# A change to a kernel

A Trainium2 kernel in raw Bass. Each change is traced through the code before it is run; then its result is given, and at the end why.

## The inputs

The reference program's inputs, by name, type and shape:

~~~text
L0_attn_x: float32 [1, 2048, 128]
L0_attn_W_in: float32 [128, 288]
L0_attn_w_conv: float32 [4, 1, 288]
L0_attn_b_conv: float32 [288]
L0_attn_theta: float32 [1, 1, 32, 4, 4]
L0_attn_decay_slopes: float32 [28]
L0_attn_anchor_slopes: float32 [4]
L0_attn_score_scale: float32 [32]
L0_attn_deriv_logits: float32 [3]
L0_attn_norm_scale: float32 [32]
L0_attn_W_re: float32 [16, 4]
L0_attn_W_im: float32 [16, 4]
L0_attn_W_out: float32 [128, 128]
L0_ffn_router_w: float32 [64, 128]
L0_ffn_correction_bias: float32 [64]
L0_ffn_up_w: float32 [64, 128, 64]
L0_ffn_down_w: float32 [64, 64, 128]
L0_ffn_shared_up_w: float32 [128, 256]
L0_ffn_shared_down_w: float32 [256, 128]
L0_c: float32 [1, 128]
L0_wmod: float32 [128, 768]
L1_attn_Wqa: float32 [128, 64]
L1_attn_Wqb: float32 [64, 128]
L1_attn_Wkva: float32 [128, 32]
L1_attn_Wkvb: float32 [32, 64]
L1_attn_Wout: float32 [128, 128]
L1_attn_bout: float32 [128]
L1_ffn_w_router: float32 [128, 8]
L1_ffn_w_gating: float32 [128, 8]
L1_ffn_w_gate: float32 [8, 128, 512]
L1_ffn_w_up: float32 [8, 128, 512]
L1_ffn_w_down: float32 [8, 512, 128]
L1_c: float32 [1, 128]
L1_wmod: float32 [128, 768]
~~~

## The kernel

This version passes the check below. Parts that the changes do not touch are left out, as marked.

~~~python
from contextlib import ExitStack
import concourse.bass as bass
from concourse import mybir
F32 = mybir.dt.float32
BF16 = mybir.dt.bfloat16
F32R = mybir.dt.float32r
ALU = mybir.AluOpType
ACT = mybir.ActivationFunctionType
AX_X = mybir.AxisListType.X
P = 128
T = 2048
D = 128
NT = T // P
CW = 512
NC = T // CW
TPC = CW // P
K0, H0, M0 = 32, 4, 4
TAPS = 4
E0, I0, ISH = 64, 64, 256
NG0, GE0, TOPG, TOPK = 8, 8, 4, 8
GP = 4
# ... lines 22 to 29 stand in the diff
QL, KVL = 64, 32
HPG = H1 // G1
PRODUCTS = ((0, 0), (0, 1), (1, 0), (1, 1), (0, 2), (2, 0))
NPART = 3
KROWS = len(PRODUCTS) * HD
# ... lines 35 to 45 left out
def attention_schedule():
    steps = [(n, j) for n in range(NITEM) for j in range(TPC * (n // G1 + 1))]
    first = {}
    for k, (n, _) in enumerate(steps):
        first.setdefault(n, k)
# ... lines 51 to 64 left out
    done = end[1]
# ... lines 66 to 84 left out
def adaln_two_layers(nc, A, out):
    ctx = ExitStack()
    with ctx:
        def sb(name, shape, dt=F32):
            return ctx.enter_context(nc.sbuf_tensor(name, shape, dt))
        def sem(name):
            return ctx.enter_context(nc.semaphore(name))
# ... lines 92 to 96 left out
        ident = sb("ident", [P, P])
        identb = sb("identb", [P, P], BF16)
# ... lines 99 to 127 left out
        PW1 = 22528
# ... lines 129 to 132 left out
        ps = ctx.enter_context(nc.psum_tensor("ps", [P, 8, CW], F32))
        at = [0]
        def take(shape, dt=F32):
            n = 1
            for s in shape:
                n *= s
            words = n if dt != BF16 else (n + 1) // 2
            if at[0] < PW1 < at[0] + words:
                at[0] = PW1
            if at[0] >= PW1:
                v = arena_b[:, at[0] - PW1:at[0] - PW1 + words]
            else:
                v = (parts if dt == F32R else arena_a)[:, at[0]:at[0] + words]
            at[0] += words
            assert at[0] <= (PW1 if dt == F32R else AW), at[0]
            if dt == BF16:
                v = v.bitcast(dt)
            if len(shape) > 1:
                names = "abcd"[:len(shape)]
                v = v.rearrange("p (" + " ".join(names) + ") -> p " + " ".join(names),
                                **{names[i]: shape[i] for i in range(1, len(shape))})
            return v
# ... lines 155 to 161 left out
        tw = take([T])
        pw = take([T])
        gate = take([T])
        yg = xn[:, :, :].rearrange("p n d -> p (n d)")
        den = take([T])
# ... lines 167 to 175 left out
        at[0] = 0
        hid0 = take([NBUF, 2, CW], F32R)
        wsp0 = take([2, 2, 2 * GP * P], F32R)
        hs0 = take([2, T], F32R)
        assert at[0] == PW0
        scores = take([NT, E0])
        sfc = take([NT, E0])
# ... lines 183 to 197 stand in the diff
        VTAIL = AW - NT * G1 * 32
        ETAIL = VTAIL - G1 * 3 * NPART * P // 2
        assert at[0] <= ETAIL, at[0]
        at[0] = ETAIL
        spread = take([G1, 3, NPART, P], BF16)
        vaug = take([NT, G1, 32])
        at[0] = 0
        qst = take([G1, NC, 2, CW], BF16)
        kst = take([G1, T], BF16)
# ... lines 207 to 209 left out
        assert at[0] <= PW1
        at[0] = PW1
        otok = xn
        ropec = take([T])
        ropes = take([T])
# ... lines 215 to 224 left out
        assert at[0] <= ETAIL, at[0]
        at[0] = 0
        hs1 = take([2, T], F32R)
        hcw = take([2, 2, T], F32R)
        wsp1 = take([2, 2, 3 * F1], F32R)
        hid1 = take([NBUF, 2, CW], F32R)
        assert at[0] == PW1
        cwT = take([T])
        cwb = take([2, T])
        hcf = take([NC, CW])
        silg = take([2, CW])
        prod1 = take([NBUF, CW])
        lg = take([NT, 2 * E1])
        ex = take([NT, 2 * E1])
        cw = take([NT, E1])
# ... lines 240 to 245 stand in the diff
        ld_a = sem("ld_a")
        ld_const = sem("ld_const")
        ld_small = sem("ld_small")
        ld_b = sem("ld_b")
        ld_c = sem("ld_c")
        ld_sel = sem("ld_sel")
# ... lines 252 to 303 left out
        sig_ready = sem("sig_ready")
        sh_up = sem("sh_up")
        sh_hid = sem("sh_hid")
        sh_down = sem("sh_down")
# ... lines 308 to 321 stand in the diff
        hs_lo = [sem(f"hs{l}_lo") for l in range(2)]
        moe_down = sem("moe_down")
        y0_ready = sem("y0_ready")
        y0_tr = sem("y0_tr")
# ... lines 326 to 380 left out
        ORDER = [x for part in SLOTS for x in part] + LAST_SLOTS
# ... lines 382 to 388 left out
        HALF = GP * NC
        MU = 2 * GP * NC
        assert MU == 2 * FT * NC
        N_IT0 = NLOAD // 2
        N_IT1 = E1 // 2
        def up0(slot, part, pair):
            return wsp0[:, slot, part, pair * P:(pair + 1) * P]
        def down0(slot, part, pair):
# ... lines 397 to 404 stand in the diff
            return range(TPC * c, TPC * c + TPC)
        def chunk(c):
            return slice(c * CW, (c + 1) * CW)
        col = {n: i for i, n in enumerate(
# ... lines 409 to 424 left out
        def _(sp):
            sp.dma_start(tc("c0"), A["L0_c"].rearrange("a (p b) -> (a p) b", b=1)).then_inc(ld_mod, 16)
            sp.dma_start(tc("c1"), A["L1_c"].rearrange("a (p b) -> (a p) b", b=1)).then_inc(ld_mod, 16)
            sp.dma_start(wmod[:, 0, :], A["L0_wmod"]).then_inc(ld_mod, 16)
            sp.dma_start(wmod[:, 1, :], A["L1_wmod"]).then_inc(ld_mod, 16)
            x_v = A["L0_attn_x"].rearrange("a (n p) d -> p (a n) d", p=P)
# ... lines 431 to 433 left out
            sp.dma_start(ident[:, :], A["ident"]).then_inc(ld_const, 16)
            sp.dma_start(blk[:, :], A["blk"]).then_inc(ld_const, 16)
            sp.dma_start(win, A["L0_attn_W_in"]).then_inc(ld_a, 16)
# ... lines 437 to 439 left out
            sp.dma_start(tw, A["dist"]).then_inc(ld_a, 16)
# ... lines 441 to 452 left out
            sp.dma_start(theta_c, A["L0_attn_theta"].rearrange("a b k h m -> (a b k h) m")).then_inc(ld_small, 16)
            sp.dma_start(dlog, A["L0_attn_deriv_logits"].rearrange("(a n) -> a n", a=1).broadcast_to([P, 3]))\
              .then_inc(ld_small, 16)
            for i, name in enumerate(("L0_attn_W_re", "L0_attn_W_im")):
                w = A[name].rearrange("(h m) j -> h (m j)", m=M0)
                sp.dma_start(wrows[:, i].rearrange("p m j -> p (m j)"),
                             w.unsqueeze(0).broadcast_to([K0, H0, M0 * H0])).then_inc(ld_small, 16)
            for i in range(2):
                n_v = A["L0_attn_norm_scale"].rearrange("(i h m) -> i h m", i=2, m=M0)[i]
                sp.dma_start(nscale[:, i, :],
                             n_v.unsqueeze(0).broadcast_to([K0, H0, M0])).then_inc(ld_small, 16)
            sp.dma_start(wo0[:, :], A["L0_attn_W_out"]).then_inc(ld_b, 16)
            sp.dma_start(rwn[:, :], A["L0_ffn_router_w"]).then_inc(ld_b, 16)
            sp.dma_start(cbias[:, :], A["L0_ffn_correction_bias"].rearrange("(a n) -> a n", a=1).broadcast_to([P, E0]))\
              .then_inc(ld_b, 16)
            up_v = A["L0_ffn_up_w"].rearrange("e d f -> d e f")
            down_v = A["L0_ffn_down_w"].rearrange("(n two) f d -> (two f) n d", two=2)
            def load0(slot, n):
                sp.dma_start(wslot[:, slot, 0:GP * P].rearrange("p (e f) -> p e f", f=I0),
                             up_v[:, bass.ds(2 * GP * n, 2 * GP), :]).then_inc(ld_w0[slot], 16)
                sp.dma_start(wslot[:, slot, GP * P:2 * GP * P].rearrange("p (n d) -> p n d", d=D),
                             down_v[:, bass.ds(GP * n, GP), :]).then_inc(ld_w0[slot], 16)
            for slot in range(2):
                load0(slot, slot)
            for dst, name in ((wqa[:, :], "L1_attn_Wqa"), (wkva[:, :], "L1_attn_Wkva"),
                              (wqb[:, 0, :], "L1_attn_Wqb"), (wkvb[:, :], "L1_attn_Wkvb"),
                              (wo1[:, :], "L1_attn_Wout"), (wr1[:, 0:E1], "L1_ffn_w_router"),
                              (wr1[:, E1:2 * E1], "L1_ffn_w_gating"), (identb[:, :], "identb"),
                              (maskqk[:, :], "maskqk"), (maskkq[:, :], "maskkq")):
                sp.dma_start(dst, A[name]).then_inc(ld_c, 16)
            sp.dma_start(bo1[:, :], A["L1_attn_bout"].rearrange("(a n) -> a n", a=1).broadcast_to([P, D]))\
              .then_inc(ld_c, 16)
            sp.dma_start(onerow[:, :], A["onerow"]).then_inc(ld_c, 16)
            sp.wait_ge(x1_ready, NC)
# ... lines 487 to 499 stand in the diff
                for which in range(2):
                    sp.dma_start(wslot[:, slot, which * F1:(which + 1) * F1],
                                 w1_views[which][bass.ds(e, 1), :, :].rearrange("a p n -> (a p) n"))\
                      .then_inc(ld_w1[slot], 16)
                sp.dma_start(wslot[:, slot, 2 * F1:3 * F1].rearrange("p (n d) -> p n d", d=D),
                             w1_views[2][bass.ds(e, 1), :, :, :].rearrange("a p n d -> (a p) n d"))\
                  .then_inc(ld_w1[slot], 16)
            sp.wait_ge(moe_down, N_IT0 * MU)
            sp.dma_start(ropec, A["ropec"]).then_inc(ld_rope, 16)
            sp.dma_start(ropes, A["ropes"]).then_inc(ld_rope, 16)
            sp.dma_start(ropek, A["ropek"].rearrange("p (a t) -> p a t", a=2)).then_inc(ld_rope, 16)
# ... lines 511 to 527 left out
            with sp.Fori(1, N_IT1) as it:
                for slot in range(2):
                    sp.wait_ge(w1_lo, it * 6 + (3 * slot - 3))
                    load1(slot, it * 2 + slot)
                    sp.wait_ge(hc_prod, it * (2 * NC) + (NC * slot - NC))
                    load_cwb(slot, it * 2 + slot)
# ... lines 534 to 540 left out
        def _(pool):
# ... lines 542 to 548 left out
            swap = wqb[:, 1, :].rearrange("p (n two) -> p n two", two=2)
            plain = wqb[:, 0, :].rearrange("p (n two) -> p n two", two=2)
            kv = wkvb[:, :].rearrange("p (n two kv) -> p n two kv", two=2, kv=2)
            wk0 = wkk[:, 0, :].rearrange("p (n two) -> p n two", two=2)
            wk1 = wkk[:, 1, :].rearrange("p (n two) -> p n two", two=2)
            wv = wkk[:, 2, :].rearrange("p (n two) -> p n two", two=2)
            g.tensor_copy(swap[:, :, 0], plain[:, :, 1]).then_inc(wk_ready, 1)
            g.tensor_copy(swap[:, :, 1], plain[:, :, 0]).then_inc(wk_ready, 1)
            g.tensor_copy(wk0, kv[:, :, :, 0]).then_inc(wk_ready, 1)
# ... lines 558 to 563 stand in the diff
                .then_inc(bias_ready, 1)
        @block.tensor
        def _(pe):
            mm = nc.tensor.matmul
            def norm(i, after=lambda c: None):
                for c in range(NC):
# ... lines 570 to 574 left out
                    for k, t in enumerate(tiles(c)):
                        last = nc.tensor.transpose(ps[:, c % 2, k * P:(k + 1) * P], xn[:, t, :], ident[:, :])
# ... lines 577 to 580 left out
            for l in range(2):
                mm(ps[:, 2, l * P:(l + 1) * P], scb[:, l, :], wmod[:, l, 2 * D:3 * D], start=True, stop=True)
                for n, j in enumerate((0, 1, 3, 4, 5)):
                    last = mm(ps[:, 3, 8 * l + n:8 * l + n + 1], wmod[:, l, j * D:(j + 1) * D],
# ... lines 585 to 587 left out
            def project(bank, grp, c, done):
# ... lines 589 to 591 left out
                last.then_inc(done, 1)
# ... lines 593 to 626 left out
            def out0(c):
# ... lines 628 to 633 left out
                for k, t in enumerate(tiles(c)):
                    last = mm(ps[:, 2 + c % 2, k * P:(k + 1) * P], yg[:, t * P:(t + 1) * P], wo0[:, :],
# ... lines 636 to 638 left out
            nc.tensor.transpose(ps[:, 7, 0:E0], rwn[:, :], ident[0:E0, 0:E0]).then_inc(rw_tr, 1)
# ... lines 640 to 650 left out
            def route0(c):
                pe.wait_ge(ln_h, 1 * NC + c + 1)
                for t in tiles(c):
                    last = mm(ps[:, 4 + t // 8, (t % 8) * E0:(t % 8 + 1) * E0],
                              hT[:, PAD + t * P:PAD + (t + 1) * P], rwT[:, :], start=True, stop=True)
                last.then_inc(lg_mm, 1)
            norm(1, lambda c: route0(c - 1) if c else None)
# ... lines 658 to 664 stand in the diff
                mm(ps[:, n % 2, :], wsh[:, 0, (n // NC) * P:(n // NC + 1) * P], rhs(n % NC),
                   start=True, stop=True).then_inc(sh_up, 1)
            def shared_down(n):
                pe.wait_ge(sh_hid, n + 1)
                if n == 0:
                    pe.wait_ge(sig_ready, 1)
                mm(ps[:, 4 + n % NC, :], wsh[:, 1, (n // NC) * P:(n // NC + 1) * P], hid[:, n % 2, :],
# ... lines 672 to 679 left out
            nc.tensor.transpose(ps[0:QL, 2, 0:P], wqa[:, :], ident[:, :])
            nc.tensor.transpose(ps[0:KVL, 3, 0:P], wkva[:, :], ident[:, :]).then_inc(wt_tr, 1)
            pe.wait_ge(wt_ready, 2)
            pe.wait_ge(wk_ready, 6)
            mm(ps[:, 2, 0:2 * D], wqaT[:, :], wqb.rearrange("p a d -> p (a d)"), start=True, stop=True)
# ... lines 685 to 722 stand in the diff
                three(ps[:, 4 + c, :], lambda i: down0((pair // GP) % 2, i, pair % GP),
# ... lines 724 to 740 stand in the diff
                if c >= 2:
                    pe.wait_ge(x2_ready, c - 1)
                for k in range(TPC):
                    last = nc.tensor.transpose(ps[:, 2 + c % 2, k * P:(k + 1) * P],
                                               yT[:, c * CW + k * P:c * CW + (k + 1) * P], ident[:, :])
                last.then_inc(y0_tr, 1)
            def queries(c):
# ... lines 748 to 753 left out
                mm(ps[:, b, :], wq[:, 0, :], rhs(c), start=True, stop=True)
                mm(ps[:, b + 1, :], wq[:, 1, :], rhs(c), start=True, stop=True).then_inc(q_mm, 1)
            def keys(c):
                pe.wait_ge(ln_h, 2 * NC + c + 1)
                mm(ps[32 * c:32 * c + 32, 6, :], wkv[:, 0, :], rhs(c), start=True, stop=True,
                   tile_position=(0, 32 * c))
                mm(ps[32 * c:32 * c + 32, 7, :], wkv[:, 1, :], rhs(c), start=True, stop=True,
                   tile_position=(0, 32 * c)).then_inc(k_mm, 1)
            def values_all():
                pe.wait_ge(rope_done, 6)
                for t in range(NT):
                    last = mm(ps[:, 4, t * 32:(t + 1) * 32], hT[:, PAD + t * P:PAD + (t + 1) * P], wkv[:, 2, :],
# ... lines 766 to 845 left out
            def sum_scores(s, pair):
# ... lines 847 to 849 left out
                if s >= 1:
                    pe.wait_ge(p2_exp, 2 * s + pair - 1)
                full = off + P if j >= TPC * c else off
                def part(i, lo, hi, stop):
                    r = slice(STRIP * i, STRIP * i + MROWS)
                    return mm(ps[:, 2 + 2 * pair + i, lo:hi], kst[r, g, j * P:(j + 1) * P],
                              qst[r, g, c, pair, lo:hi], start=True, stop=stop)
# ... lines 857 to 937 left out
            def sum1(n0, k, first, last_one):
                e, ft, c = k // (FT * NC), k // NC % FT, k % NC
                pe.wait_ge(ffn_lo, n0 + (k + 1))
                three(ps[:, 4 + c, :], lambda i: w1(e, i, 2, ft), lambda i: hid1[:, k % NBUF, i, :],
                      first, last_one).then_inc(ffn_down, 1)
# ... lines 943 to 971 left out
        def _(act):
            a = nc.scalar.activation
            own = [0]
            def step(ins):
                own[0] += 1
                ins.then_inc(s_a, 1)
            def settle():
                act.wait_ge(s_a, own[0])
            def norm(i, after=lambda c: None):
# ... lines 981 to 983 left out
                for c in range(NC + 1):
                    if c < NC:
                        act.wait_ge(ln_var, i * NC + c + 1)
                        a(sd[:, TPC * c:TPC * c + TPC], mv[:, TPC * c:TPC * c + TPC, 1], ACT.Sqrt).then_inc(ln_sd, 1)
# ... lines 988 to 1004 left out
            def gates(c):
                act.wait_ge(zg_mm, c + 1)
                a(gate[:, chunk(c)], ps[:, 5, :], ACT.Silu, bias=tc("bgate")).then_inc(gate_ready, 1)
            def trig(c):
# ... lines 1009 to 1014 left out
                nc.scalar.activation(nsc_copy, nsc, ACT.Copy).then_inc(trig_ready, 1)
# ... lines 1016 to 1022 left out
            def root(c):
                act.wait_ge(q_ready, c + 1)
                a(ssq, ssq, ACT.Sqrt).then_inc(rt_ready, 1)
# ... lines 1026 to 1041 left out
            for c in range(NC):
                act.wait_ge(zs_lin, c + 1)
                a(pw[:, chunk(c)], pw[:, chunk(c)], ACT.Exp).then_inc(zs_exp, 1)
            gates(0)
            act.wait_ge(rw_tr, 1)
            a(rwT[:, :], ps[:, 7, 0:E0], ACT.Copy).then_inc(rw_ready, 1)
# ... lines 1048 to 1058 left out
            def high0(slot, n, loaded):
                if loaded is not None:
                    act.wait_ge(ld_w0[slot], loaded)
                a(wsp0[:, slot, 0, piece(n)], wslot[:, slot, piece(n)], ACT.Copy).then_inc(w0_hi, 1)
# ... lines 1063 to 1066 left out
            for n in range(NSH * NC):
# ... lines 1068 to 1070 left out
                step(a(relu[:, n % 2, :], ps[:, n % 2, :], ACT.Relu))
                settle()
                a(hid[:, n % 2, :], relu[:, n % 2, :], ACT.Square).then_inc(sh_hid, 1)
            act.wait_ge(wt_tr, 1)
            a(wqaT[:, :], ps[0:QL, 2, 0:P], ACT.Copy).then_inc(wt_ready, 1)
            a(wkvaT[:, :], ps[0:KVL, 3, 0:P], ACT.Copy).then_inc(wt_ready, 1)
            act.wait_ge(wm_mm, 1)
            a(wq.rearrange("p a d -> p (a d)"), ps[:, 2, 0:2 * D], ACT.Copy).then_inc(wm_ready, 1)
# ... lines 1079 to 1113 stand in the diff
                a(yT[:, chunk(c)], ps[:, 4 + c, :], ACT.Copy, scale=modc[:, 0, 4:5]).then_inc(y0_ready, 1)
            def stack_copy(e, bank):
                act.wait_ge(stack_mm, e + 1)
                c, g, kind = STACKS[e]
                if kind:
                    a(qst[:, g, c, kind - 1, :], ps[:, bank, :], ACT.Copy).then_inc(stack_ready, 1)
                else:
                    a(kst[:, g, chunk(c)], ps[:, bank, :], ACT.Identity, bias=onerow[:, :]).then_inc(stack_ready, 1)
# ... lines 1122 to 1133 left out
            a(vaug[:, :, :, 0:HD], ps[:, 4, :].rearrange("p (n g d) -> p n g d", g=G1, d=HD), ACT.Copy)\
                .then_inc(v_ready, 1)
            slots(SLOTS[0][NITEM0:])
            def copy_out(n, steps):
# ... lines 1138 to 1140 left out
                a(oT[:, n % 2, :], ps[:, 6, :], ACT.Copy).then_inc(o_copy, 1)
            scale = float(HD) ** -0.5
            for s, (n, j) in enumerate(STEPS):
# ... lines 1144 to 1146 left out
                for pair in range(2):
                    act.wait_ge(p2_mm, 2 * s + pair + 1)
                    if s >= 2:
                        act.wait_ge(pv_mm, s - 1)
                    a(probs[:, s % 2, 2 * pair:2 * pair + 2, off:CW],
                      ps[:, 2 + 2 * pair:4 + 2 * pair, off:CW], ACT.Exp, scale=scale).then_inc(p2_exp, 1)
# ... lines 1153 to 1157 left out
            def high1(slot, n, loaded):
                if loaded is not None:
                    act.wait_ge(ld_w1[slot], loaded)
                a(wsp1[:, slot, 0, piece(n)], wslot[:, slot, piece(n)], ACT.Copy).then_inc(w1_hi, 1)
# ... lines 1162 to 1165 left out
            def high_stream(slot, c, n):
                act.wait_ge(hc_prod, n + 1)
                a(hcw[:, slot, 0, chunk(c)], hcf[:, c, :], ACT.Copy).then_inc(hc_hi, 1)
# ... lines 1169 to 1171 left out
            def high_hid(n0, k):
                act.wait_ge(ffn_prod, n0 + (k + 1))
                a(hid1[:, k % NBUF, 0, :], prod1[:, k % NBUF, :], ACT.Copy).then_inc(ffn_hi, 1)
# ... lines 1175 to 1191 left out
            a(cwT[0:E1, :].rearrange("p (c t) -> p c t", c=NC), ps[0:E1, 0:4, :], ACT.Copy).then_inc(cwT_ready, 1)
# ... lines 1193 to 1196 left out
            for c in range(NC):
                if c == 0:
                    act.wait_ge(ffn_down, N_IT1 * MU)
                a(y1T[:, chunk(c)], ps[:, 4 + c, :], ACT.Copy, scale=modc[:, 1, 4:5]).then_inc(y1_ready, 1)
        @block.vector
        def _(dve):
            v = nc.vector
            own = [0]
            def step(ins):
                own[0] += 1
                ins.then_inc(s_v, 1)
            def settle():
                dve.wait_ge(s_v, own[0])
            def chain(ins):
                step(ins)
                settle()
# ... lines 1213 to 1235 left out
            for l in range(2):
                v.tensor_copy(scb[:, l, :], tiny[:, 2 + l:3 + l].broadcast_to([P, P])).then_inc(scb_ready, 1)
# ... lines 1238 to 1259 left out
            for grp in range(2):
                cols = slice(grp * D, (grp + 1) * D)
# ... lines 1262 to 1274 left out
            def front(c):
# ... lines 1276 to 1281 left out
                v.tensor_tensor(phi[:, b], ang[:, b], phi[:, b], ALU.subtract).then_inc(phi_ready, 1)
# ... lines 1283 to 1315 left out
            def gated(c):
# ... lines 1317 to 1321 left out
                v.tensor_tensor(yg[:, chunk(c)], ps[:, 6 + c % 2, :], fac[:, 1, :], ALU.mult).then_inc(yg_ready, 1)
            def residual(c, bank, mm_done, done):
                dve.wait_ge(mm_done, c + 1)
                v.tensor_tensor(xt[:, TPC * c:TPC * c + TPC, :].rearrange("p n d -> p (n d)"),
                                ps[:, bank, :],
                                xt[:, TPC * c:TPC * c + TPC, :].rearrange("p n d -> p (n d)"), ALU.add)\
                    .then_inc(done, 1)
# ... lines 1329 to 1339 left out
            chain(v.scalar_tensor_tensor(tc("sp"), tc("lsl"), tc("esl"), tc("rsl"), ALU.mult, ALU.mult))
            chain(v.tensor_tensor(tc("sp"), tc("sp"), tc("zsl"), ALU.add))
            chain(v.scalar_tensor_tensor(tc("sp"), tc("slope"), 0.0, tc("sp"), ALU.max, ALU.add))
# ... lines 1343 to 1357 left out
            for c in range(NC):
                dve.wait_ge(zs_mm, c + 1)
                chain(v.tensor_scalar(pw[:, chunk(c)], ps[:, 2 + c % 2, :], tc("ss"), tc("ssb"), ALU.mult, ALU.add))
                v.tensor_scalar(pw[:, chunk(c)], pw[:, chunk(c)], 20.0, -20.0, ALU.min, ALU.max).then_inc(zs_lin, 1)
            dve.wait_ge(tw_ready, 1)
            for c in range(NC):
                dve.wait_ge(zs_exp, c + 1)
                v.tensor_tensor(pw[:, chunk(c)], pw[:, chunk(c)], tw[:, chunk(c)], ALU.mult).then_inc(pw_ready, 1)
# ... lines 1366 to 1385 left out
            def low_h(l):
                for c in range(NC):
                    dve.wait_ge(ln_h, (2 * l + 1) * NC + c + 1)
                    hs = (hs0, hs1)[l]
                    v.tensor_tensor(hs[:, 1, chunk(c)], hT[:, PAD + c * CW:PAD + (c + 1) * CW],
                                    hs[:, 0, chunk(c)].bitcast(F32), ALU.subtract).then_inc(hs_lo[l], 1)
            def low0(slot, n, count):
                dve.wait_ge(w0_hi, count)
                v.tensor_tensor(wsp0[:, slot, 1, piece(n)], wslot[:, slot, piece(n)],
                                wsp0[:, slot, 0, piece(n)].bitcast(F32), ALU.subtract).then_inc(w0_lo, 1)
# ... lines 1396 to 1422 left out
            settle()
# ... lines 1424 to 1428 left out
            for t in range(NT):
                step(v.max(top8[:, t, :], gs_v[:, t, :]))
            settle()
            chain(v.memset(top8[:, :, TOPG:], BIG))
            for t in range(NT):
                step(v.match_replace(left_v[:, t, :], top8[:, t, :], gs_v[:, t, :], -BIG))
            settle()
            chain(v.tensor_scalar(gm, left, -BIG / 2, None, ALU.is_lt))
            chain(v.tensor_tensor(msk.rearrange("p n (g e) -> p (n g) e", e=GE0), grp, per_group(gm), ALU.mult))
            for t in range(NT):
                step(v.max(top8[:, t, :], msk[:, t, :]))
            settle()
            for t in range(NT):
                step(v.match_replace(b1[:, t, :], top8[:, t, :], msk[:, t, :], -BIG))
            settle()
            chain(v.scalar_tensor_tensor(b2, b1, -BIG / 2, scores, ALU.is_lt, ALU.mult))
# ... lines 1445 to 1503 stand in the diff
            norm(2, added1)
            chain(v.memset(mx, -BIG))
            dve.wait_ge(ld_rope, 48)
            def rope_q(c):
# ... lines 1508 to 1511 left out
                elif c >= 2:
                    dve.wait_ge(split_ready, c - 1)
                v.tensor_tensor(ra[:, b, :], ps[:, bank, :], ropec[:, chunk(c)], ALU.mult).then_inc(rope_done, 1)
                v.tensor_tensor(rb[:, b, :], ps[:, bank + 1, :], ropes[:, chunk(c)], ALU.mult).then_inc(rope_done, 1)
# ... lines 1516 to 1518 left out
            def split(parts3, x):
                chain(v.tensor_copy(parts3[:, 0, :], x))
                chain(v.tensor_tensor(x, x, parts3[:, 0, :], ALU.subtract))
                chain(v.tensor_copy(parts3[:, 1, :], x))
                return v.tensor_tensor(parts3[:, 2, :], x, parts3[:, 1, :], ALU.subtract)
# ... lines 1524 to 1583 left out
            def maxima(n, count):
# ... lines 1585 to 1588 left out
                v.tensor_tensor(nm2[:, 1, :], nmx, nm2[:, 0, :], ALU.subtract).then_inc(nm_ready, 1)
# ... lines 1590 to 1605 left out
            def low1(slot, n, count):
                dve.wait_ge(w1_hi, count)
                v.tensor_tensor(wsp1[:, slot, 1, piece(n)], wslot[:, slot, piece(n)],
                                wsp1[:, slot, 0, piece(n)].bitcast(F32), ALU.subtract).then_inc(w1_lo, 1)
# ... lines 1610 to 1632 left out
            def low_stream(slot, c, n):
                dve.wait_ge(hc_hi, n + 1)
                v.tensor_tensor(hcw[:, slot, 1, chunk(c)], hcf[:, c, :],
                                hcw[:, slot, 0, chunk(c)].bitcast(F32), ALU.subtract).then_inc(hc_lo, 1)
# ... lines 1637 to 1641 left out
            def low_hid(n0, k):
                dve.wait_ge(ffn_hi, n0 + (k + 1))
                v.tensor_tensor(hid1[:, k % NBUF, 1, :], prod1[:, k % NBUF, :],
                                hid1[:, k % NBUF, 0, :].bitcast(F32), ALU.subtract).then_inc(ffn_lo, 1)
# ... lines 1646 to 1684 left out
def _constants():
    import numpy as np
    f32 = np.float32
    def bf16_bits(x):
        return (x.astype(f32).view(np.uint32) >> 16).astype(np.uint16)
    ident = np.eye(P, dtype=f32)
    i = np.arange(P)
    later = (i[None, :] > i[:, None])
    pos = np.arange(T, dtype=f32)
    dist = np.broadcast_to(pos[None, :], (P, T)).copy()
    n_anchor = 4
    dist[0:(K0 - n_anchor) * H0] = (T - 1 - pos)[None, :]
    freq = (1.0 / np.float32(10000.0) ** (np.arange(0, HD, 2, dtype=f32) / f32(HD))).astype(f32)
    ang = (pos[:, None] * freq[None, :]).astype(f32).astype(np.float64)
# ... lines 1699 to 1709 stand in the diff
            for a, (x, y) in enumerate(PRODUCTS):
                for strip in range(2):
                    m = STRIP * strip + a * HD + e
                    for c in range(NC):
                        spread[32 * c + g * HD + e, g, 0, y, m] = 1.0
                    for pair in range(2):
                        spread[(HPG * g + 2 * pair + strip) * HD + e, g, 1 + pair, x, m] = 1.0
    onerow = ((i % STRIP >= KROWS) & (i % STRIP < MROWS)).astype(f32)[:, None]
    ropek = np.stack([x.reshape(P, NC, CW)[0:32].transpose(1, 0, 2).reshape(P, CW) for x in (cos, sin)], 1)
    return {
        "spread": bf16_bits(spread.reshape(P, -1)), "onerow": np.ascontiguousarray(onerow),
        "ropek": np.ascontiguousarray(ropek.reshape(P, -1), dtype=f32),
        "ident": ident, "identb": bf16_bits(ident),
# ... lines 1723 to 1729 stand in the diff
    import concourse.bacc as bacc
    from concourse.bass_utils import run_bass_kernel_spmd
    nc = bacc.Bacc("TRN2", target_bir_lowering=False, num_devices=1)
    arrays, aps = {}, {}
    every = {name: np.ascontiguousarray(inputs[name]) for name in _INS}
    every.update(_constants())
    for name, a in every.items():
        arrays[f"in_{name}"] = a
        aps[name] = nc.dram_tensor(f"in_{name}", a.shape, mybir.dt.from_np(a.dtype), kind="ExternalInput").ap()
        if a.dtype == np.uint16:
            aps[name] = aps[name].bitcast(BF16)
    out = nc.dram_tensor("out_0", (1, T, D), F32, kind="ExternalOutput").ap()
# ... lines 1742 to 1744 left out
~~~

## The check

Each version is built for the chip and then run in the instruction-level simulator with its race detector on. The run must end, and the outputs must be finite and agree with the reference within bounds. A version can fail by a data race, a semaphore race, a deadlock, NaN or inf, wrong values, a read of memory that it has not written, or a refusal by the build. The simulator fills memory that was never written with NaN and refuses most reads of bytes that still belong to an earlier tile.

## Change 1, to the kernel above

~~~diff
--- before.py
+++ after.py
@@ -22,8 +22,8 @@
 NPAIR = E0 // 2
 NLOAD = NPAIR // GP
 NSH = ISH // P
-EH = E0 // 2
-NCB = 3 * EH
+NCBUF = 4
+NCOPY = 4
 LOOK = 3
 NBUF = LOOK + 1
 H1, G1, HD = 16, 4, 8
@@ -183,15 +183,15 @@
         msk = take([NT, E0])
         b1 = take([NT, E0])
         b2 = take([NT, E0])
-        comb3 = take([2, NT, 3, EH], BF16)
-        combT = take([2, T], BF16)
-        sel = take([NPAIR // 2, P], BF16)
+        at[0] = PW1 - NCBUF * T
+        cbw = take([NCBUF, T])
         gsm = take([7, NT * NG0])
         top8 = take([NT, 8])
         wsum = take([3, NT])
         wsh = take([2, ISH])
-        relu = take([NBUF, CW])
+        relu = take([2, CW])
         hid = take([2, CW])
+        scT = take([T])
         yT = take([T])
         sq0 = take([NBUF, CW])
         prod0 = take([NBUF, CW])
@@ -240,6 +240,7 @@
         sm = take([6, NT * 2])
         y1T = take([T])
         obuf = take([NT, D])
+        sc_dram = nc.dram_tensor("root_weights", [NCOPY, E0, T], F32).ap()
         cw_dram = nc.dram_tensor("expert_weights", [E1, T], F32).ap()
         ld_x = [sem(f"ld_x{c}") for c in range(NC)]
         ld_mod = sem("ld_mod")
@@ -308,14 +309,13 @@
         comb_ready = sem("comb_ready")
         comb_tr = sem("comb_tr")
         comb_T = sem("comb_T")
-        comb_TL = sem("comb_TL")
+        st_sc = sem("st_sc")
+        ld_cfirst = sem("ld_cfirst")
+        ld_cb = [sem(f"ld_cb{b}") for b in range(NCBUF)]
         moe_up = sem("moe_up")
-        moe_cb = sem("moe_cb")
-        moe_relu = sem("moe_relu")
         moe_sq = sem("moe_sq")
         moe_prod = sem("moe_prod")
         moe_hi = sem("moe_hi")
-        moe_hi_own = sem("moe_hi_own")
         moe_lo = sem("moe_lo")
         w0_hi = sem("w0_hi")
         w0_lo = sem("w0_lo")
@@ -397,8 +397,6 @@
             return wsp0[:, slot, part, GP * P + pair * P:GP * P + (pair + 1) * P]
         def w1(slot, part, which, ft):
             return wsp1[:, slot, part, which * F1 + ft * P:which * F1 + (ft + 1) * P]
-        def comb_bank(c):
-            return 2 - 2 * (c % 2)
         def piece(n):
             return slice(n * CW, (n + 1) * CW)
         def tiles(c):
@@ -487,13 +485,40 @@
             sp.dma_start(wsh[:, 0, :], A["L0_ffn_shared_up_w"]).then_inc(ld_sel, 16)
             sp.dma_start(wsh[:, 1, :].rearrange("p (n d) -> p n d", d=D),
                          A["L0_ffn_shared_down_w"].rearrange("(n p) d -> p n d", p=P)).then_inc(ld_sel, 16)
-            sp.dma_start(sel, A["sel"].rearrange("p (n f) -> p n f", f=P)).then_inc(ld_sel, 16)
             sp.dma_start(spread, A["spread"].rearrange("p (g k a m) -> p g k a m", g=G1, k=3, a=NPART))\
               .then_inc(ld_e, 16)
-            with sp.Fori(1, N_IT0) as it:
+            for c in range(NC):
+                sp.wait_ge(comb_T, c + 1)
+                sp.dma_start(sc_dram[:, :, chunk(c)].rearrange("r e t -> e r t"),
+                             scT[0:E0, chunk(c)].unsqueeze(1).broadcast_to([E0, NCOPY, CW])).then_inc(st_sc, 16)
+            def load_cb(buf, pair, cols=slice(0, T), done=None):
+                for e in range(2):
+                    rows = cbw[e * I0:(e + 1) * I0, buf, cols]
+                    row = sc_dram[:, bass.ds(2 * pair + e, 1), cols].rearrange("r a t -> a r t")
+                    sp.dma_start(rows, row.broadcast_to([I0 // NCOPY, NCOPY, cols.stop - cols.start]))\
+                      .then_inc(done if done else ld_cb[buf], 16)
+            for c in range(NC):
+                sp.wait_ge(st_sc, 16 * (c + 1))
+                load_cb(0, 0, chunk(c), ld_cfirst)
+            for pair in range(1, NCBUF):
+                load_cb(pair, pair)
+            sp.wait_ge(w0_lo, 2)
+            load0(0, 2)
+            for pair in range(NCBUF, 2 * GP):
+                sp.wait_ge(moe_prod, NC * (pair - NCBUF + 1))
+                load_cb(pair % NCBUF, pair)
+            def refill(it, last):
                 for slot in range(2):
-                    sp.wait_ge(w0_lo, it * 4 + (2 * slot - 2))
-                    load0(slot, it * 2 + slot)
+                    if not (last and slot):
+                        sp.wait_ge(w0_lo, it * 4 + 2 * slot)
+                        load0(1 - slot, it * 2 + (1 + slot))
+                    for k in range(GP):
+                        pair = slot * GP + k
+                        sp.wait_ge(moe_prod, it * MU + NC * (pair - NCBUF + 1))
+                        load_cb(pair % NCBUF, it * (2 * GP) + pair)
+            with sp.Fori(1, N_IT0 - 1) as it:
+                refill(it, False)
+            refill(N_IT0 - 1, True)
             w1_views = [A["L1_ffn_w_gate"], A["L1_ffn_w_up"],
                         A["L1_ffn_w_down"].rearrange("e (n p) d -> e p n d", p=P)]
             def load1(slot, e):
@@ -558,6 +583,14 @@
             g.tensor_copy(wk1[:, :, 0], kv[:, :, 1, 0]).then_inc(wk_ready, 1)
             g.tensor_copy(wk1[:, :, 1], kv[:, :, 0, 0]).then_inc(wk_ready, 1)
             g.tensor_copy(wv, kv[:, :, :, 1]).then_inc(wk_ready, 1)
+            def low_unit(n0, k):
+                pool.wait_ge(moe_sq, n0 + (k + 1))
+                pool.wait_ge(moe_hi, n0 + (k + 1))
+                g.tensor_tensor(hid0[:, k % NBUF, 1, :], sq0[:, k % NBUF, :],
+                                hid0[:, k % NBUF, 0, :].bitcast(F32), ALU.subtract).then_inc(moe_lo, 1)
+            with pool.Fori(0, N_IT0) as it:
+                for k in range(MU):
+                    low_unit(it * MU, k)
             pool.wait_ge(ln_xn, 3 * NC)
             pool.wait_ge(wo1_ready, 1)
             g.tensor_tensor(xt[:, :, :], xt[:, :, :], bo1[:, :].unsqueeze(1).broadcast_to([P, NT, D]), ALU.add)\
@@ -658,7 +691,7 @@
             route0(NC - 1)
             def rhs(c):
                 return hT[:, PAD + c * CW:PAD + (c + 1) * CW]
-            pe.wait_ge(ld_sel, 48)
+            pe.wait_ge(ld_sel, 32)
             def shared_up(n):
                 if n >= 2:
                     pe.wait_ge(sh_hid, n - 1)
@@ -685,38 +718,26 @@
             mm(ps[:, 3, 0:3 * G1 * HD], wkvaT[:, :], wkk.rearrange("p a d -> p (a d)"), start=True, stop=True)\
                 .then_inc(wm_mm, 1)
             pe.wait_ge(wm_ready, 2)
-            for c in range(NC):
-                pe.wait_ge(comb_ready, 2)
-                if c >= 2:
-                    pe.wait_ge(comb_T, c - 1)
-                    pe.wait_ge(comb_TL, c - 1)
-                b = comb_bank(c)
-                pc = ps[:, b:b + 2, :].bitcast(BF16)
+            pe.wait_ge(comb_ready, 1)
+            for c in range(NC):
                 for k, t in enumerate(tiles(c)):
-                    nc.tensor.transpose(pc[0:NCB, 0, k * P:(k + 1) * P],
-                                        comb3[:, 0, t].rearrange("p s e -> p (s e)"), identb[:, :])
-                    last = nc.tensor.transpose(pc[0:NCB, 1, k * P:(k + 1) * P],
-                                               comb3[:, 1, t].rearrange("p s e -> p (s e)"), identb[:, :])
+                    last = nc.tensor.transpose(ps[0:E0, c, k * P:(k + 1) * P], b1[:, t, :], ident[:, :])
                 last.then_inc(comb_tr, 1)
-            pe.wait_ge(comb_T, NC)
-            pe.wait_ge(comb_TL, NC)
             def three(bank, w, x, start, stop):
                 mm(bank, w(0), x(0), start=start, stop=False)
                 mm(bank, w(0), x(1), start=False, stop=False)
                 return mm(bank, w(1), x(0), start=False, stop=stop)
-            def look0(base, k, n0, loads):
+            def look0(k, n0, loads):
                 pair, c = k // NC, k % NC
                 slot = (pair // GP) % 2
                 if k % HALF == 0:
                     pe.wait_ge(w0_lo, loads)
-                if n0 is not None:
-                    pe.wait_ge(moe_relu, n0 + (k - 1))
-                three(ps[:, k % 2, :], lambda i: up0(slot, i, pair % GP), lambda i: hs0[:, i, chunk(c)],
+                if n0 is None:
+                    pe.wait_ge(comb_T, k + 1)
+                else:
+                    pe.wait_ge(moe_prod, n0 + (k - 3))
+                three(ps[:, k % 4, :], lambda i: up0(slot, i, pair % GP), lambda i: hs0[:, i, chunk(c)],
                       True, True).then_inc(moe_up, 1)
-                if n0 is not None:
-                    pe.wait_ge(moe_prod, n0 + (k - 1))
-                w = sel[0:NCB, bass.ds(base + pair % GP, 1), :].rearrange("p a f -> p (a f)")
-                mm(ps[:, 2 + k % 2, :], w, combT[0:NCB, slot, chunk(c)], start=True, stop=True).then_inc(moe_cb, 1)
             def sum0(n0, k, last_one):
                 pair, c = k // NC, k % NC
                 pe.wait_ge(moe_lo, n0 + (k + 1))
@@ -724,17 +745,25 @@
                       lambda i: hid0[:, k % NBUF, i, :], False, last_one).then_inc(moe_down, 1)
             pe.wait_ge(hs_lo[0], NC)
             for k in range(LOOK):
-                look0(0, k, 0 if k >= 2 else None, 2)
-            with pe.Fori(0, N_IT0 - 1) as it:
+                look0(k, None, 2)
+            look0(LOOK, None, 2)
+            sum0(0, 0, False)
+            for k in range(1, MU):
+                if k + LOOK < MU:
+                    look0(k + LOOK, 0, 4)
+                else:
+                    look0(k + LOOK - MU, MU, 6)
+                sum0(0, k, False)
+            with pe.Fori(1, N_IT0 - 1) as it:
                 for k in range(MU):
                     if k + LOOK < MU:
-                        look0(it * GP, k + LOOK, it * MU, it * 4 + 4)
+                        look0(k + LOOK, it * MU, it * 4 + 4)
                     else:
-                        look0(it * GP + GP, k + LOOK - MU, it * MU + MU, it * 4 + 6)
+                        look0(k + LOOK - MU, it * MU + MU, it * 4 + 6)
                     sum0(it * MU, k, False)
             for k in range(MU):
                 if k + LOOK < MU:
-                    look0((N_IT0 - 1) * GP, k + LOOK, (N_IT0 - 1) * MU, N_IT0 * 4)
+                    look0(k + LOOK, (N_IT0 - 1) * MU, N_IT0 * 4)
                 sum0((N_IT0 - 1) * MU, k, k >= MU - NC)
             for c in range(NC):
                 pe.wait_ge(y0_ready, c + 1)
@@ -1079,35 +1108,20 @@
             a(wkv.rearrange("p a d -> p (a d)"), ps[:, 3, 0:3 * G1 * HD], ACT.Copy).then_inc(wm_ready, 1)
             for c in range(NC):
                 act.wait_ge(comb_tr, c + 1)
-                a(combT[0:NCB, 1, chunk(c)], ps[0:NCB, comb_bank(c) + 1, 0:CW // 2].bitcast(BF16), ACT.Copy)\
-                    .then_inc(comb_TL, 1)
-            def relu0(n0, k):
-                act.wait_ge(moe_up, n0 + (k + 1))
-                a(relu[:, k % NBUF, :], ps[:, k % 2, :], ACT.Relu).then_inc(moe_relu, 1)
-            def sq_unit(n0, k):
-                act.wait_ge(moe_relu, n0 + (k + 1))
-                a(sq0[:, k % NBUF, :], relu[:, k % NBUF, :], ACT.Square).then_inc(moe_sq, 1)
-            def high_unit(n0, k):
+                a(scT[0:E0, chunk(c)], ps[0:E0, c, :], ACT.Sqrt).then_inc(comb_T, 1)
+            def square_unit(n0, k):
                 act.wait_ge(moe_prod, n0 + (k + 1))
-                a(hid0[:, k % NBUF, 0, :], prod0[:, k % NBUF, :], ACT.Copy).then_inc(moe_hi, 1)
-            def units0(n0, nb, loads, last_iteration):
+                a(sq0[:, k % NBUF, :], prod0[:, k % NBUF, :], ACT.Square).then_inc(moe_sq, 1)
+                a(hid0[:, k % NBUF, 0, :], prod0[:, k % NBUF, :], ACT.Square).then_inc(moe_hi, 1)
+            def units0(n0, loads, last_iteration):
                 for k in range(MU):
-                    two, one = ((n0, k + i) if k + i < MU else (nb, k + i - MU) for i in (2, 1))
-                    if one[0] is not None:
-                        sq_unit(*one)
-                    if k % 4 != 3:
-                        high_unit(n0, k)
-                    if two[0] is not None:
-                        relu0(*two)
+                    square_unit(n0, k)
                     half, u = k // HALF, k % HALF
                     if u in (4, 6) and not (last_iteration and half):
                         high0((half + 1) % 2, u // 2 - 2, loads * 16 + (32 if half == 0 else 64))
-            relu0(0, 0)
-            relu0(0, 1)
-            sq_unit(0, 0)
             with act.Fori(0, N_IT0 - 1) as it:
-                units0(it * MU, it * MU + MU, it * 2, False)
-            units0((N_IT0 - 1) * MU, None, (N_IT0 - 1) * 2, True)
+                units0(it * MU, it * 2, False)
+            units0((N_IT0 - 1) * MU, (N_IT0 - 1) * 2, True)
             for c in range(NC):
                 if c == 0:
                     act.wait_ge(moe_down, N_IT0 * MU)
@@ -1445,59 +1459,33 @@
             chain(v.tensor_reduce(wsum[:, 0, :], b2, AX_X, ALU.add))
             chain(v.tensor_scalar(wsum[:, 1, :], wsum[:, 0, :], 1e-20, None, ALU.add))
             chain(v.reciprocal(wsum[:, 2, :], wsum[:, 1, :]))
-            chain(v.scalar_tensor_tensor(b1, b2, 2.5, wsum[:, 2, :].unsqueeze(2).broadcast_to([P, NT, E0]),
-                                         ALU.mult, ALU.mult))
-            def by_load(x, q):
-                return x.rearrange("p n (i q x) -> p q n i x", q=2, x=2 * GP)[:, q]
-            def part(q, m):
-                return comb3[:, q, :, m, :].rearrange("p n (i x) -> p n i x", x=2 * GP)
-            for q in range(2):
-                step(v.tensor_copy(part(q, 0), by_load(b1, q)))
-            settle()
-            for q in range(2):
-                step(v.tensor_tensor(by_load(b2, q), by_load(b1, q), part(q, 0), ALU.subtract))
-            settle()
-            for q in range(2):
-                step(v.tensor_copy(part(q, 1), by_load(b2, q)))
-            settle()
-            for q in range(2):
-                v.tensor_tensor(part(q, 2), by_load(b2, q), part(q, 1), ALU.subtract).then_inc(comb_ready, 1)
+            v.scalar_tensor_tensor(b1, b2, 2.5, wsum[:, 2, :].unsqueeze(2).broadcast_to([P, NT, E0]),
+                                   ALU.mult, ALU.mult).then_inc(comb_ready, 1)
             dve.wait_ge(ld_c, 16 * 12)
             step(v.tensor_tensor(wo1[:, :], wo1[:, :], gar[:, 1, :], ALU.mult))
             settle()
             v.tensor_tensor(bo1[:, :], bo1[:, :], gar[:, 1, :], ALU.mult).then_inc(wo1_ready, 1)
-            def prod_unit(n0, k):
-                dve.wait_ge(moe_sq, n0 + (k + 1))
-                dve.wait_ge(moe_cb, n0 + (k + 1))
-                v.tensor_tensor(prod0[:, k % NBUF, :], ps[:, 2 + k % 2, :], sq0[:, k % NBUF, :], ALU.mult)\
-                    .then_inc(moe_prod, 1)
-            def low_unit(n0, h0, k):
-                if k % 4 == 3:
-                    dve.wait_ge(moe_prod, n0 + (k + 1))
-                    v.tensor_copy(hid0[:, k % NBUF, 0, :], prod0[:, k % NBUF, :]).then_inc(moe_hi_own, 1)
-                    dve.wait_ge(moe_hi_own, h0 + (k // 4 + 1))
-                else:
-                    dve.wait_ge(moe_hi, h0 * 3 + (k + 1 - (k + 1) // 4))
-                v.tensor_tensor(hid0[:, k % NBUF, 1, :], prod0[:, k % NBUF, :],
-                                hid0[:, k % NBUF, 0, :].bitcast(F32), ALU.subtract).then_inc(moe_lo, 1)
-            def units0(n0, nb, h0, loads, last_iteration):
+            def prod_unit(n0, it, k, first):
+                pair, c = k // NC, k % NC
+                if first and pair == 0:
+                    dve.wait_ge(ld_cfirst, 32 * (c + 1))
+                elif c == 0:
+                    passed = 32 if pair % NCBUF == 0 else 0
+                    dve.wait_ge(ld_cb[pair % NCBUF], it * (32 * 2 * GP // NCBUF) + (32 * (pair // NCBUF + 1) - passed))
+                dve.wait_ge(moe_up, n0 + (k + 1))
+                v.scalar_tensor_tensor(prod0[:, k % NBUF, :], ps[:, k % 4, :], 0.0, cbw[:, pair % NCBUF, chunk(c)],
+                                       ALU.max, ALU.mult).then_inc(moe_prod, 1)
+            def units0(n0, it, loads, last_iteration, first=False):
                 for k in range(MU):
-                    n = (n0, k + 1) if k + 1 < MU else (nb, 0)
-                    if n[0] is not None:
-                        prod_unit(*n)
-                    low_unit(n0, h0, k)
+                    prod_unit(n0, it, k, first)
                     half, u = k // HALF, k % HALF
                     if u in (5, 7) and not (last_iteration and half):
                         m = (u - 5) // 2
                         low0((half + 1) % 2, m, loads * 2 + (2 * half + 3 + m))
-            for c in range(NC):
-                dve.wait_ge(comb_tr, c + 1)
-                v.tensor_copy(combT[0:NCB, 0, chunk(c)], ps[0:NCB, comb_bank(c), 0:CW // 2].bitcast(BF16))\
-                    .then_inc(comb_T, 1)
-            prod_unit(0, 0)
-            with dve.Fori(0, N_IT0 - 1) as it:
-                units0(it * MU, it * MU + MU, it * (MU // 4), it * 2, False)
-            units0((N_IT0 - 1) * MU, None, (N_IT0 - 1) * MU // 4, (N_IT0 - 1) * 2, True)
+            units0(0, 0, 0, False, True)
+            with dve.Fori(1, N_IT0 - 1) as it:
+                units0(it * MU, it, it * 2, False)
+            units0((N_IT0 - 1) * MU, N_IT0 - 1, (N_IT0 - 1) * 2, True)
             def added1(c):
                 residual(c, 2 + c % 2, y0_tr, x2_ready)
                 dve.wait_ge(x2_ready, c + 1)
@@ -1699,11 +1687,6 @@
     d = i % HD
     cos = np.cos(ang).astype(f32).T[d // 2]
     sin = np.sin(ang).astype(f32).T[d // 2] * np.where(d % 2 == 0, -1.0, 1.0).astype(f32)[:, None]
-    sel = np.zeros((P, NPAIR // 2, P), f32)
-    for n in range(NPAIR // 2):
-        for j in range(2):
-            for m in range(3):
-                sel[m * EH + 2 * n + j, n, j * I0:(j + 1) * I0] = 1.0
     spread = np.zeros((P, G1, 3, NPART, P), f32)
     for g in range(G1):
         for e in range(HD):
@@ -1723,7 +1706,6 @@
         "maskqk": bf16_bits(np.where(later, -BIG, 0.0)), "maskkq": bf16_bits(np.where(later.T, -BIG, 0.0)),
         "blk": (i[:, None] // H0 == i[None, :] // H0).astype(f32), "dist": dist,
         "ropec": np.ascontiguousarray(cos, dtype=f32), "ropes": np.ascontiguousarray(sin, dtype=f32),
-        "sel": bf16_bits(sel.reshape(P, NPAIR // 2 * P)),
     }
 def kernel(**inputs):
     import numpy as np
~~~

### Trace

1. Hunks in order.
 - Constants: EH and NCB go; NCBUF = 4 and NCOPY = 4 arrive.
 - Layout: comb3, combT and sel go. cbw is placed at PW1 - NCBUF * T, relu shrinks, scT is new.
 - DRAM: sc_dram [4, 64, 2048].
 - Semaphores: st_sc, ld_cfirst and ld_cb[4] arrive; comb_TL, moe_cb, moe_relu and moe_hi_own go.
 - SP: stores scT, loads cbw, and peels and reorders the weight refills.
 - Pool: takes over low_unit.
 - PE: ld_sel 32, fp32 transposes of b1 into banks 0-3, look0 over four banks, first iteration peeled.
 - ACT: Sqrt to scT, then two Squares per unit.
 - DVE: max-times-cbw, no low part.
 - Constants: the sel input goes.

2. Layout. PW0 = 4096 + 4096 + 4096 = 12288 words. scores ends at 13312, sfc at 14336, msk at 15360, b1 at 16384, b2 at 17408. cbw starts at 22528 - 8192 = 14336, so its buffer 0 lies on msk and b1, and buffer 1 begins on b2. It ends exactly at PW1, so the straddle test is false and gsm starts in arena_b, as before.
 Upper part: 896 + 128 + 48 + 512 + 1024 + 1024 + 4 * 2048 = 11824 words, against 10800 before. AW is not printed, so the ETAIL total cannot be formed from printed lines.

3. Can a cbw load overwrite b1 while PE still reads it? SP's first loop runs `sp.wait_ge(comb_T, c + 1)` for all four c before any load is issued. comb_T = 4 means all four Sqrts are done, hence all sixteen transposes. msk and b2 are last read before comb_ready. The overlay is closed by that wait.

4. Arithmetic. prod0 = max(up, 0) * sqrt(w), and its square is relu(up)^2 * w, what the old path made. b1 is built from masked scores and appears non-negative. The transpose of b1[:, t, :] gives [64, 128] in `ps[0:E0, c, ...]`, fp32 with ident. DVE reads PSUM once and SBUF once, which the Trainium skill's PSUM page allows. Pool's operands are all SBUF.

5. Ring hazards, middle unit k = 10. PE order is look0(k + 3), then sum0(k), so look0(10) follows sum0(6), which waits moe_lo 7. Thus the low part of unit 6 is finished, and prod0, sq0 and hid0 slot 2 have no reader but sum0(6). Matmuls complete in program order, so moe_up 11 covers it. Bank 10 % 4 = 2 needs moe_prod 7, which is unit 6's read. First trips: look0(0..3) wait comb_T 1..4, so the Sqrt has left that bank. At the turn, look0(0, MU, 6) waits moe_prod 32 - 3 = 29, unit 28 on bank 0. These close.

6. Weight refills. NLOAD = 8, N_IT0 = 4. Load 2 waits w0_lo 2. it = 1: load 3 after w0_lo 4, load 4 after 6. it = 2: loads 5 and 6. Last: load 7 after 12. ACT at it = 1, half 0 needs ld_w0[1] >= 64, loads 1 and 3. In the last trip it needs 96 + 32 = 128, loads 1, 3, 5 and 7. All agree.

7. Does SP's sequential order deadlock? After load 2 it waits moe_prod 4, 8, 12, 16 for pairs 4-7. Units 0-15 need only pairs 0-3 and the initial weights. Refill(1) waits w0_lo 4, made at k = 5 and 7 of it = 0; then moe_prod 20, 24, 28, 32; then w0_lo 6, made at k = 21 and 23 from load 2. Each is reached without the DMA queued behind it.

8. cbw counts. Buffer 0, pair 4: 0 + 64 - 32 = 32, its first ld_cb[0] load. it = 1, pair 0: 64, pairs 4 and 8. it = 1, pair 1: 64 + 32 = 96, pairs 1, 5 and 9. Each load waits for the previous pair's reads through moe_prod, and that pair was read only after its own full count, so these waits name complete totals.

9. Source shape of load_cb: [4, 1, n] becomes [1, 4, n], broadcast to [16, 4, n], against a [64, n] destination. The wrows load already pairs [32, 4, 16] with [128, 16]. All four copies are stored by the [64, 4, 512] store, so no DRAM byte is unwritten in principle.

10. Are the DMA waits on st_sc unambiguous? The four stores go out with only comb_T between them, each `.then_inc(st_sc, 16)`. Nothing waits for one store to land before the next is issued. Afterwards come `sp.wait_ge(st_sc, 16 * (c + 1))` and the load of chunk c. The Trainium skill's DMA page says a DMA's 16 increments come from engines that finish independently, and that two DMAs in flight on one semaphore can fill a count before the earlier has landed. st_sc = 16 can be, say, twelve increments of store 0 plus four of store 1. The chunk 0 load could then read root_weights bytes still being written. Only the wait for 64 is sound.

11. The same question on ld_cfirst. load_cb(0, 0, chunk(c), ld_cfirst) adds 2 * 16 per chunk. Between chunks SP waits only on st_sc, never on ld_cfirst, so up to eight loads are in flight. DVE uses `dve.wait_ge(ld_cfirst, 32 * (c + 1))`: 32 can be met with part of chunk 1's increments while an engine of chunk 0 is late. DVE would read cbw[:, 0, 0:512] early. Being on one SP queue gives no order of completion by the same page. No further line between issue and use closes this. By contrast ld_x is one semaphore per chunk, and the printed totals of ld_rope (48) and ld_c (16 * 12) name complete groups.

12. Remaining places. ld_sel 32 matches its two remaining printed loads. yT moved up by 1024 words; whether ropek, loaded at moe_down's end, touches it rests on lines 215 to 224, which are left out. Removed semaphores have no printed waiter left. moe_lo is now incremented by Pool alone, moe_hi by ACT alone.

13. Weighing. Ring slots, refills and the cbw overlay hold. The open fault is partial-count waits on semaphores shared by DMAs in flight: st_sc is met first, ld_cfirst next. Values would probably come out right where DMAs finish in order, so a detector has to name it. The forecast is a semaphore race at the st_sc or ld_cfirst waits, with a pass remaining possible if same-queue DMAs are taken as ordered.

Verdict before the run: it fails with a semaphore race (chance of passing: 40 in 100).

### Result

The version failed with a semaphore race.

~~~text
SemaphoreRace: SP (I-109) waits for semaphore $175 st_sc >= 16, which can be met by SP (I-101) (incremented it to 16) and also by SP (I-107) (incremented it to 64): on hardware the wait may pass after either.
~~~

## Trying a fix

Step 10 found this fault: st_sc ($175) >= 16 is met by I-101, but the later store I-107 brings the same semaphore to 64. Step 11 names the same slip on ld_cfirst. Both waits must name the complete totals, 16 * NC and 32 * NC, which needs no further semaphores.

~~~diff
--- before.py
+++ after.py
@@ -499,5 +499,5 @@
                       .then_inc(done if done else ld_cb[buf], 16)
             for c in range(NC):
-                sp.wait_ge(st_sc, 16 * (c + 1))
+                sp.wait_ge(st_sc, 16 * NC)
                 load_cb(0, 0, chunk(c), ld_cfirst)
             for pair in range(1, NCBUF):
@@ -1469,5 +1469,5 @@
                 pair, c = k // NC, k % NC
                 if first and pair == 0:
-                    dve.wait_ge(ld_cfirst, 32 * (c + 1))
+                    dve.wait_ge(ld_cfirst, 32 * NC)
                 elif c == 0:
                     passed = 32 if pair % NCBUF == 0 else 0
~~~

Four stores make 64 and eight loads make 128, so each wait can pass only after every DMA on its semaphore has landed. No deadlock follows: all stores and first loads are issued without waiting for a product. No semaphore or space is added. A second fault may still be hidden, chiefly in the moved yT region or the new loops, whose left-out neighbours cannot be read. The printed waits there trace through, so a pass is the likelier outcome. Chance of passing: 76 in 100.

The patched version passed the check.

The pass confirms that full totals at both waits close the race, in the simulator; the patched version was not run on a chip. No run tested either hunk alone, so a race report at `ld_cfirst` is not proven. The patch cures the fault but orders more than needed: chunk 0's load now waits for all four stores, and DVE's first product for all eight loads. "Both waits must name the complete totals" is too strong: one semaphore per chunk also suffices.

## Why change 1 failed

The rule is on the Trainium skill's DMA page: each engine of a DMA adds its own +1 as it finishes, so with several DMAs in flight on one semaphore a count below their total does not say which DMA has landed. Before the change the routing weights stayed on chip, in `combT`, and PE waited on `comb_T` and `comb_TL`, each incremented by one compute engine. By that page a chip could read `root_weights` bytes not yet written (not run).

The trace in hindsight. The forecast was right, and step 10 decided it. Step 11 applies the same rule to `ld_cfirst`: its waits at 32, 64 and 96 fall below the total of 128. The message does not reach it, and the patched version waits for that total.

The patched version leaves the `ld_cb` counts of step 8, the rings of step 5 and the refills of step 6 unchanged, so the simulator accepts them. Its pass also settles, for the simulator, the doubts on left-out lines in steps 2 (AW) and 12 (`ropek`).

To carry over. When a change issues several DMAs on one semaphore without awaiting each, check every wait whose count is below the total that can be issued by then. It cannot tell which DMA has landed, unless each DMA that it does not count is ordered after that wait or after the landing of the DMAs that it counts. A wait for the full total can, and so can one semaphore per DMA group, waited for at that group's full count, which keeps the groups apart.
